# A change to a kernel

A Trainium2 kernel in raw Bass. Each change is traced through the code before it is run; then its result is given, and at the end why.

## The inputs

From the reference program:

~~~python
kernel_name = 'mk_flamingo_gated_d4_seqx_r8_b4f111'
~~~

The reference program's inputs, by name, type and shape:

~~~text
x: float32 [16, 128, 128]
ctx_1024: float32 [16, 128, 128]
mask_BxS2_bk0: bool [16, 128]
mask_Bx1xSxS2_ik1: int32 [16, 1, 128, 128]
mask_Bx1x1xS2_ik0: int32 [16, 1, 1, 128]
g_xattn: float32 [4]
g_ffn: float32 [4]
L0_xattn_ln_x_g: float32 [128]
L0_xattn_ln_x_b: float32 [128]
L0_xattn_ln_l_g: float32 [128]
L0_xattn_ln_l_b: float32 [128]
L0_xattn_q_gamma: float32 [64]
L0_xattn_k_gamma: float32 [64]
L0_xattn_W_q: float32 [128, 128]
L0_xattn_W_kv: float32 [128, 256]
L0_xattn_W_out: float32 [128, 128]
L0_xattn_b_out: float32 [128]
L0_ffn_gate_weight: float32 [16, 128]
L0_ffn_expert_up: float32 [16, 128, 64]
L0_ffn_expert_down: float32 [16, 64, 128]
L0_ffn_shared_up: float32 [128, 256]
L0_ffn_shared_down: float32 [256, 128]
L1_xattn_Wq: float32 [128, 1024]
L1_xattn_Wk: float32 [128, 1024]
L1_xattn_Wv: float32 [128, 1024]
L1_xattn_Wo: float32 [1024, 128]
L1_xattn_bo: float32 [128]
L1_ffn_W_fc: float32 [512, 128]
L1_ffn_b_fc: float32 [512]
L1_ffn_A_fc: float32 [16, 128]
L1_ffn_B_fc: float32 [512, 16]
L1_ffn_W_proj: float32 [128, 512]
L1_ffn_b_proj: float32 [128]
L1_ffn_A_proj: float32 [16, 512]
L1_ffn_B_proj: float32 [128, 16]
L2_xattn_Wq: float32 [128, 128]
L2_xattn_bq: float32 [128]
L2_xattn_Wk: float32 [128, 128]
L2_xattn_bk: float32 [128]
L2_xattn_Wv: float32 [128, 128]
L2_xattn_bv: float32 [128]
L2_xattn_Wo: float32 [128, 128]
L2_xattn_bo: float32 [128]
L2_ffn_gate_w: float32 [8, 128]
L2_ffn_expert_w: float32 [8, 128, 128]
L2_ffn_expert_b: float32 [8, 128]
L2_ffn_combine_w: float32 [128, 128]
L3_xattn_wq: float32 [128, 128]
L3_xattn_bq: float32 [128]
L3_xattn_wk: float32 [128, 128]
L3_xattn_bk: float32 [128]
L3_xattn_wv: float32 [128, 128]
L3_xattn_bv: float32 [128]
L3_xattn_wo: float32 [128, 128]
L3_xattn_bo: float32 [128]
L3_ffn_gate_weight: float32 [32, 128]
L3_ffn_e_score_correction_bias: float32 [32]
L3_ffn_experts_gate_up: float32 [32, 128, 128]
L3_ffn_experts_down: float32 [32, 128, 64]
L3_ffn_shared_gate_w: float32 [128, 128]
L3_ffn_shared_up_w: float32 [128, 128]
L3_ffn_shared_down_w: float32 [128, 128]
~~~

## The kernel

This version passes the check below. Parts that the changes do not touch are left out, as marked.

~~~python
import concourse.bass as bass
from concourse import mybir
from contextlib import ExitStack
F32 = mybir.dt.float32
BF16 = mybir.dt.bfloat16
I32 = mybir.dt.int32
U8 = mybir.dt.uint8
ALU = mybir.AluOpType
ACT = mybir.ActivationFunctionType
AX = mybir.AxisListType
P = 128
NB = 16
T = NB * P
GB = 4
NG = NB // GB
GT = GB * P
LN_EPS = 1e-5
MASKED = -float(2.0 ** 100)
ROUND = 12582912.0
COLS = ["ln_x_g", "ln_x_b", "ln_l_g", "ln_l_b", "q_gamma", "k_gamma", "b_out0", "bo1", "b_proj",
        "bq2", "bk2", "bq3", "bk3"]
COL = {n: i for i, n in enumerate(COLS)}
C_BFC = len(COLS)
# ... lines 24 to 31 stand in the diff
        for j in range(per):
            step(i, j)
    with eng.Fori(first, n_outer) as i:
        for j in range(per):
            step(i, j)
    for j in range(longest_lag):
        step(n_outer, j)
def back(i, j, lag, per, n_outer):
    j -= lag
    while j < 0:
        i, j = i - 1, j + per
    if isinstance(i, int) and not 0 <= i < n_outer:
        return None
    return i, j
def wait_count(eng, sem, n):
    if isinstance(n, int) and n <= 0:
        return
    eng.wait_ge(sem, n)
class Kernel:
    def __init__(self, nc, ctx, dram, out):
        self.nc, self.ctx, self.dram, self.out = nc, ctx, dram, out
        self.psum = ctx.enter_context(nc.psum_tensor("psum", [P, 8, 512], F32))
        self.bank = [self.psum[:, i, :] for i in range(8)]
        sb = self.sb
        self.x = sb("x", [P, T])
        self.xnt = sb("xnt", [P, T])
        self.ctx_tok = sb("ctx_tok", [P, T])
        self.ctxt = sb("ctxt", [P, T])
        self.big = [sb(f"big{i}", [P, T]) for i in range(3)]
        self.negb = sb("negb", [P, T])
        self.mask16 = self.negb[:, 0:T // 2].bitcast(BF16)
        self.ident = sb("ident", [P, P])
        self.headmask8 = sb("headmask8", [P, 16])
        self.headmask64 = sb("headmask64", [P, 2])
# ... lines 66 to 72 stand in the diff
        self.mask3p = sb("mask3p", [96, 2, P], BF16)
        self.cols = sb("cols", [P, NCOL])
        self.rows = sb("rows", [P, NROW])
        self.gate = sb("gate", [P, 8])
        self.gbias = sb("gbias", [P, 8])
        self.mv = sb("mv", [P, NB * 2])
        self.bn = sb("bn", [P, 2 * 6])
        self.x_new = sb("x_new", [P, 2, P])
        self.mv_new = sb("mv_new", [P, 2, 2])
        self.rstd = sb("rstd", [P, 5 * NB])
        self.mask0 = sb("mask0", [P, T], U8)
        self.mask2 = sb("mask2", [P, T], I32)
        self.w = {}
        self.sels = sb("sels", [P, 2048], BF16)
        self.combt = sb("combt", [P, T], BF16)
# ... lines 88 to 94 stand in the diff
        one = self.nc.alloc_semaphore(name)
        self.own.append(one)
        return one
    def stage(self, make, *args, **named):
        self.own = []
        make(self, *args, **named)
        for one in self.own:
            self.nc.gpsimd.sem_clear(one)
        for one in self.cleared:
            self.nc.release_semaphore(one)
        self.cleared = self.own
    def set_full_mask(self, dve, stepped, done):
        dve.tensor_scalar(self.mask16, self.mask2[:, :], 0.0, MASKED, ALU.is_equal, ALU.mult).then_inc(done, 1)
    def full_mask_rows(self, b):
        return self.ident16[:, :], self.mask16[:, b * P:(b + 1) * P]
    def set_key_mask(self, dve, stepped, done):
# ... lines 111 to 122 left out
        dve.sem_inc(done, 1)
    def key_mask_rows(self, b):
        return self.pick[:, b, :], self.mask3p[:, 0, :]
    def col(self, name):
        return self.cols[:, COL[name]:COL[name] + 1]
class Arena:
    def __init__(self, k):
        self.k, self.at = k, 0
    def take(self, words, pattern=None, **sizes):
        a = self.k.work[:, self.at:self.at + words]
        self.at += words
        assert self.at <= 13 * 1024, self.at
        return a.rearrange(pattern, **sizes) if pattern else a
# ... lines 136 to 159 left out
def load_and_constants(k):
# ... lines 161 to 174 left out
    with nc.Block() as block:
        @block.sync
        def _(sp):
            for dst, name in early_loads:
                src = d[name]
                sp.dma_start(dst[:, :], src).then_inc(early, 16)
            sp.dma_start(k.mask0[:, :], d["mask0"].broadcast_to([P, T])).then_inc(k.late[0], 16)
            sp.dma_start(k.ctxt[:, :], d["ctxt"]).then_inc(ctxt_loaded, 16)
# ... lines 183 to 185 left out
        def _(pool):
            pool.memset(k.ident[:, :], 0.0).then_inc(made, 1)
# ... lines 188 to 207 left out
            for part in range(3):
                pool.wait_ge(ones, 8 + part)
                pool.affine_select(out=k.pick[:, :, :], in_=k.pick[:, :, :], compare_op=ALU.not_equal,
                                   fill=1.0, base=-32 * part, pattern=[[-1, NB], [0, P]],
                                   channel_multiplier=1).then_inc(ones, 1)
            pool.wait_ge(made, 8)
            pool.tensor_copy(k.ident16[:, :], k.ident[:, :]).then_inc(ones, 1)
        @block.scalar
        def _(act):
            act.wait_ge(early, 64)
            act.activation(k.gate[:, :], k.rows[:, R_G:R_G + 8], ACT.Tanh).then_inc(tanh_done, 1)
        @block.vector
        def _(dve):
            dve.memset(k.gbias[:, :], 0.0).then_inc(conv, 1)
            dve.wait_ge(tanh_done, 1)
            dve.wait_ge(conv, 1)
            for s, name in k.tail_bias.items():
                dve.tensor_tensor(k.gbias[:, s:s + 1], k.gate[:, s:s + 1], k.col(name), ALU.mult)\
                   .then_inc(conv, 1)
            dve.wait_ge(early, 64)
# ... lines 228 to 234 stand in the diff
            dve.tensor_reduce(k.headmask4[:, :], k.headmask8[:, :].rearrange("p (g i) -> p i g", g=4), AX.X,
                              ALU.add).then_inc(conv, 1)
def load_into_free(k, block, pairs):
    @block.sync
    def _(sp):
        sp.wait_ge(k.late[2], k.late_count[2])
        for dst, src in pairs:
            sp.dma_start(dst[:, :], src).then_inc(k.late[3], 16)
            k.late_count[3] += 16
def normalise(k, tag, src, dst, dst_t=None, gain=None, bias=None, stats=False, twice=False, loads=()):
# ... lines 245 to 247 left out
    mv = k.mv[:, :].rearrange("p (b two) -> p b two", two=2)
    var, std, r, t, r2 = (k.rstd[:, n * NB:(n + 1) * NB] for n in range(5))
    with nc.Block() as block:
# ... lines 251 to 253 left out
        def _(dve):
            done = [0]
            def link(ins):
                done[0] += 1
                ins.then_inc(chain, 1)
                dve.wait_ge(chain, done[0])
            if stats:
                bn = k.work[:, 12 * 1024:12 * 1024 + 6 * NB].rearrange("p (b c) -> p b c", b=NB)
# ... lines 262 to 290 left out
        def _(act):
# ... lines 292 to 296 left out
            if dst_t is not None:
                for g in range(NG):
                    act.wait_ge(turned, g + 1)
                    act.activation(dst_t[:, g * GT:(g + 1) * GT], k.bank[g][:, :], ACT.Identity,
                                   scale=gain if gain is not None else 1.0,
                                   bias=bias if bias is not None else 0.0).then_inc(copied, 1)
# ... lines 303 to 311 left out
def residual(k, dve, sub, b, psum, added, stated, slot, n):
    xb = k.x[:, bass.ds(b * P, P)]
    if sub == 7:
        dve.tensor_tensor(xb, psum, xb, ALU.add).then_inc(added, 1)
        return
    new, bn, mean_var = k.x_new[:, slot, :], k.bn[:, 6 * slot:6 * slot + 6], k.mv_new[:, slot, :]
    dve.tensor_tensor(new, psum, xb, ALU.add).then_inc(added, 1)
    dve.wait_ge(added, n + 1)
    dve.bn_stats(bn, new).then_inc(stated, 1)
    dve.wait_ge(stated, 2 * n + 1)
    dve.tensor_scalar(xb, new, 1.0, None, ALU.mult)
    dve.bn_aggr(mean_var, bn).then_inc(stated, 1)
    dve.wait_ge(stated, 2 * n + 2)
    dve.tensor_scalar(k.mv[:, bass.ds(b * 2, 2)], mean_var, 1.0, None, ALU.mult)
def l0_queries_keys_values(k, lat_t, ctxn_t, qn, kl, kc, v):
    nc, bank = k.nc, k.bank
    a = Arena(k)
    sq = a.take(2 * 3 * P, "p (n c) -> p n c", n=2)
    total, root, inv = (a.take(12, "p (n h) -> p n h", n=2) for _ in range(3))
    normed = a.take(2 * 3 * P, "p (n c) -> p n c", n=2)
    S = {n: k.sem("l0p_" + n) for n in
         ("proj", "sq", "total", "root", "guard", "inv", "scaled", "turn", "copied")}
    wq, wkv = k.w["wq0"], k.w["wkv0"]
    def heads(x):
        return x.rearrange("p (h c) -> p h c", c=64)
    with nc.Block() as block:
# ... lines 338 to 341 left out
        def _(pe):
            pe.wait_ge(k.late[0], k.late_count[0])
            for n in range(NB + 2):
                if n < NB:
                    own, other, s = bank[n % 2], bank[2 + n % 2], slice(n * P, (n + 1) * P)
# ... lines 347 to 416 left out
    nc, bank, sub = k.nc, k.bank, 0
    a = Arena(k)
    qm = a.take(2 * 256, "p (n h c) -> p n h c", n=2, h=2)
    prob = a.take(2 * 512, "p (n c) -> p n c", n=2)
    probt = a.take(2 * 512, "p (n c) -> p n c", n=2)
    nmax = a.take(4, "p (n h) -> p n h", n=2)
    rsum = a.take(4, "p (n h) -> p n h", n=2)
    rinv = a.take(4, "p (n h) -> p n h", n=2)
    on = a.take(P)
    ot = a.take(P)
    yt = a.take(P)
    S = {n: k.sem("l0a_" + n) for n in
         ("qm", "score", "mask", "max", "exp", "turn", "pt", "pv", "inv", "on", "tail1", "ot",
          "proj", "yt", "tail2", "added", "stated")}
    per = 2
    def num(i, j):
        return i * per + j
    tail = Tail(k, S, sub, num, on, ot, yt, k.w["wo0"], 6)
# ... lines 435 to 528 left out
        self.k, self.S, self.sub, self.num = k, S, sub, num
        self.on, self.ot, self.yt, self.wo = on, ot, yt, wo
        self.turned, self.proj, self.back = k.bank[5], k.bank[proj_bank], k.bank[7]
# ... lines 532 to 570 left out
def small_head_attention(k, tag, sub, names, bias_q, bias_k, bv, bo, mask_rows, set_mask, weights_of):
    nc, bank, psum = k.nc, k.bank, k.psum
    a = Arena(k)
    qt = a.take(2 * GT, "p (n c) -> p n c", n=2)
    kt = a.take(2 * GT, "p (n c) -> p n c", n=2)
# ... lines 576 to 578 left out
    prob = a.take(2 * T, "p (n c) -> p n c", n=2)
    probt = a.take(4 * 512, "p (n c) -> p n c", n=4)
    nmax = a.take(2 * 16, "p (n h) -> p n h", n=2)
    rinv = a.take(P)
    ot = a.take(2 * P, "p (n c) -> p n c", n=2)
    bn = a.take(6)
    wq, wk, wv, wo = (k.w[n] for n in names)
    scale = 8.0 ** -0.5
    S = {n: k.sem(f"{tag}_" + n) for n in
         ("setup", "stepped", "zero", "proj", "k", "q", "v", "km", "vp", "score", "max", "sub", "exp", "turn", "pt", "pv",
          "inv", "on", "out", "added", "stated", "xb")}
# ... lines 590 to 597 left out
    with nc.Block() as block:
# ... lines 599 to 601 left out
            def project(g, which, out):
                s = slice(g * GT, (g + 1) * GT)
                if which == 0:
                    mm = pe.matmul(out[:, :], wk[:, :], k.ctxt[:, s], start=True, stop=True)
                elif which == 1:
                    mm = pe.matmul(out[:, :], wq[:, :], k.xnt[:, s], start=True, stop=True)
                else:
                    for b in range(GB):
                        mm = pe.matmul(out[:, b * P:(b + 1) * P],
                                       k.ctxt[:, (g * GB + b) * P:(g * GB + b + 1) * P], wv[:, :],
                                       start=True, stop=True)
                mm.then_inc(S["proj"], 1)
            def score(b):
                c, q = b % 2, qt[:, (b // GB) % 2, (b % GB) * P:(b % GB + 1) * P]
                for half in range(2):
                    if b:
                        pe.wait_ge(S["sub"], 2 * b - 1 + half)
                    for g in (2 * half, 2 * half + 1):
                        lhs, rhs = mask_rows(b)
                        pe.matmul(bank[g][:, :].rearrange("p (i c) -> p i c", i=4), lhs,
                                  rhs.unsqueeze(1).broadcast_to([rhs.shape[0], 4, P]),
                                  start=True, stop=False)
                pe.wait_ge(S["q"], b // GB + 1)
                pe.wait_ge(S["km"], b + 1)
                for g in range(4):
                    r = slice(32 * g, 32 * g + 32)
                    mm = pe.matmul(bank[g][:, :], q[r, :], km[r, c, :, :].rearrange("p i c -> p (i c)"),
                                   start=False, stop=True)
                mm.then_inc(S["score"], 1)
            def turn(b, g):
                n = 4 * b + g
                if g % 2 == 0:
                    pe.wait_ge(S["exp"], 2 * b + g // 2 + 1)
                if n >= 2:
                    pe.wait_ge(S["pt"], n - 1)
                for i in range(4):
                    h = 4 * g + i
                    mm = pe.transpose(bank[4 + g % 2][:, i * P:(i + 1) * P],
                                      prob[:, b % 2, h * P:(h + 1) * P], k.ident[:, :])
                mm.then_inc(S["turn"], 1)
            def gather(b):
                pe.wait_ge(S["vp"], b + 1)
                if b:
                    pe.wait_ge(S["on"], b)
                for g in range(4):
                    pe.wait_ge(S["pt"], 4 * b + g + 1)
                    for i in range(4):
                        r, h = slice(32 * i, 32 * i + 32), 4 * g + i
                        pe.matmul(bank[6][r, 0:P], vp[:, b % 2, h * 32:(h + 1) * 32],
                                  probt[:, g, i * P:(i + 1) * P],
                                  start=(g == 0), stop=False, skip_group_check=True)
                    for i in range(4):
                        r = slice(32 * i, 32 * i + 32)
                        mm = pe.matmul(bank[6][r, P:2 * P], k.ones8[:, g, :],
                                       probt[:, g, i * P:(i + 1) * P],
                                       start=False, stop=(g == 3), skip_group_check=True)
                mm.then_inc(S["pv"], 1)
# ... lines 659 to 691 left out
        def _(pool):
            xv = k.x[:, :].rearrange("p (b c) -> p b c", b=NB)
            pool.memset(vp[:, :, :], 0.0).then_inc(S["zero"], 1)
            for b in range(NB + 1):
# ... lines 696 to 704 left out
                if b:
# ... lines 706 to 712 left out
                    src = vr[:, (m // GB) % 2, (m % GB) * P:(m % GB + 1) * P]
# ... lines 714 to 721 left out
        def _(act):
            def evict(g, which, src):
                if which == 0:
                    act.activation(kt[:, g % 2, :], src[:, :], ACT.Identity, bias=bias_k).then_inc(S["k"], 1)
                elif which == 1:
                    act.activation(qt[:, g % 2, :], src[:, :], ACT.Identity, scale=scale, bias=bias_q)\
                       .then_inc(S["q"], 1)
                else:
                    act.activation(vr[:, g % 2, :], src[:, :], ACT.Copy).then_inc(S["v"], 1)
# ... lines 731 to 733 left out
            for b in range(NB):
                for half in range(2):
                    act.wait_ge(S["sub"], 2 * b + half + 1)
                    p = prob[:, b % 2, half * 1024:(half + 1) * 1024]
                    act.activation(p, p, ACT.Exp).then_inc(S["exp"], 1)
                for g in range(4):
                    act.wait_ge(S["turn"], 4 * b + g + 1)
                    act.activation(probt[:, g, :], bank[4 + g % 2][:, :], ACT.Copy).then_inc(S["pt"], 1)
# ... lines 742 to 745 left out
        def _(dve):
            gate = k.gate[:, sub:sub + 1]
            def residual_of(b):
                xb = k.x[:, b * P:(b + 1) * P]
                dve.wait_ge(S["out"], b + 1)
                dve.scalar_tensor_tensor(out=xb, in0=bank[7][:, 0:P], scalar=gate, in1=xb, op0=ALU.mult,
                                         op1=ALU.add).then_inc(S["added"], 1)
                dve.wait_ge(S["added"], b + 1)
                dve.bn_stats(bn, xb).then_inc(S["stated"], 1)
                dve.wait_ge(S["stated"], 2 * b + 1)
                dve.bn_aggr(k.mv[:, 2 * b:2 * b + 2], bn).then_inc(S["stated"], 1)
            def normalise_of(b):
                dve.wait_ge(S["pv"], b + 1)
                dve.reciprocal(rinv, bank[6][:, P:2 * P]).then_inc(S["inv"], 1)
                dve.wait_ge(S["inv"], b + 1)
                dve.tensor_tensor(ot[:, b % 2, :], bank[6][:, 0:P], rinv, ALU.mult).then_inc(S["on"], 1)
            dve.wait_ge(k.late[weights_of], k.late_count[weights_of])
            set_mask(dve, S["stepped"], S["setup"])
            dve.wait_ge(S["xb"], 1)
            for b in range(NB):
                dve.wait_ge(S["score"], b + 1)
# ... lines 767 to 770 left out
                if b >= 2:
                    dve.wait_ge(S["turn"], 4 * (b - 1))
                for half in range(2):
                    s = psum[:, 2 * half:2 * half + 2, :].rearrange("p n (i c) -> p (n i) c", i=4)
                    dve.wait_ge(S["max"], 2 * b + half + 1)
                    dve.tensor_tensor(prob[:, b % 2, half * 1024:(half + 1) * 1024]
                                      .rearrange("p (h c) -> p h c", c=P), s,
                                      nmax[:, b % 2, 8 * half:8 * half + 8].unsqueeze(2)
                                      .broadcast_to([P, 8, P]), ALU.add).then_inc(S["sub"], 1)
                if b >= 2:
                    residual_of(b - 2)
                if b >= 1:
                    normalise_of(b - 1)
# ... lines 784 to 953 stand in the diff
    a = Arena(k)
    h1 = a.take(2 * GT, "p (n c) -> p n c", n=2)
    h2 = a.take(2 * GT, "p (n c) -> p n c", n=2)
    h3 = a.take(2 * GT, "p (n c) -> p n c", n=2)
    yt = a.take(GT)
    total = a.take(2 * GT, "p (n c) -> p n c", n=2)
    new, bn, mean_var = a.take(GT), a.take(6 * GB, "p (b c) -> p b c", b=GB), a.take(2 * GB)
    S = {n: k.sem(f"{tag}_" + n) for n in
         ("up", "act", "summed", "second", "made_dve", "made_act", "down", "yt", "tail", "added", "stated", "stored")}
# ... lines 963 to 968 left out
    def wait_hidden(eng, g, j):
        if by_dve[j]:
            eng.wait_ge(S["made_dve"], g * NV + sum(by_dve[:j + 1]))
        else:
            eng.wait_ge(S["made_act"], g * (J - NV) + j + 1 - sum(by_dve[:j + 1]))
# ... lines 974 to 976 left out
    with nc.Block() as block:
        @block.tensor
        def _(pe):
            def step(i, j):
# ... lines 981 to 991 left out
                if one_down and (at := back(i, j, 2, J, NG)) and at[1] == J - 1:
                    pe.wait_ge(S["summed"], (at[0] + 1) * (J - 1))
                    wait_count(pe, S["yt"], at[0])
                    pe.matmul(bank[6][:, :], tiles[0][4], total[:, (J - 1) % 2, :], start=True,
                              stop=True).then_inc(S["down"], 1)
                if not one_down and (at := back(i, j, 2, J, NG)):
                    n, m = at[0] * J + at[1], at[1] % 2
                    wait_hidden(pe, *at)
                    if at[1] == 0:
                        wait_count(pe, S["yt"], at[0])
                    pe.matmul(bank[6][:, :], tiles[at[1]][4], h3[:, m, :], start=(at[1] == 0),
                              stop=(at[1] == J - 1)).then_inc(S["down"], 1)
                if (at := back(i, j, 3, J, NG)) and at[1] == J - 1:
                    pe.wait_ge(S["yt"], at[0] + 1)
                    wait_count(pe, S["added"], at[0])
# ... lines 1007 to 1009 left out
                    mm.then_inc(S["tail"], 1)
            peeled(pe, NG, J, step, 3)
        @block.scalar
        def _(act):
            def step(i, j):
                if (at := back(i, j, 2, J, NG)) and at[1] == J - 1:
                    act.wait_ge(S["down"], (at[0] + 1) * (1 if one_down else J))
                    wait_count(act, S["tail"], at[0])
                    act.activation(yt, bank[6][:, :], ACT.Identity, scale=k.gate[:, sub:sub + 1],
                                   bias=k.gbias[:, sub:sub + 1]).then_inc(S["yt"], 1)
                if at := back(i, j, 0, J, NG):
                    n, m = at[0] * J + at[1], at[1] % 2
                    _, bias, _, sel, _ = tiles[at[1]]
                    act.wait_ge(S["up"], n + 1)
                    if by_dve[at[1]]:
                        wait_last_hidden(act, at)
                        act.activation(h1[:, m, :], bank[m][:, :], function,
                                       bias=bias if bias is not None else 0.0).then_inc(S["act"], 1)
                    else:
                        wait_count(act, S["down"], n + 1 - free(at[1]))
                        act.activation(h3[:, m, :], bank[m][:, :], function,
                                       bias=bias if bias is not None else 0.0)\
                           .then_inc(S["made_act"], 1)
            peeled(act, NG, J, step, 3)
        @block.vector
        def _(dve):
            experts = sum(t[3] is not None for t in tiles)
            def step(i, j):
                if at := back(i, j, 0, J, NG):
# ... lines 1039 to 1050 left out
                    elif by_dve[t]:
# ... lines 1052 to 1059 left out
                        else:
                            src = bank[4 + m] if sel is not None else bank[2 + m]
# ... lines 1062 to 1078 left out
                        dve.tensor_tensor(xg, bank[7][:, :], xg, ALU.add).then_inc(S["added"], 1)
                    else:
                        dve.tensor_tensor(new, bank[7][:, :], xg, ALU.add).then_inc(S["added"], 1)
# ... lines 1082 to 1109 left out
def route(k, tag, E, groups, top_groups, top, kind, gate_w, rbias=None, factor=1.0, width=64,
          weights_of=0):
    nc, bank = k.nc, k.bank
# ... lines 1113 to 1115 left out
    def take():
        return a.take(TE, "p (t e) -> p t e", t=NB)
# ... lines 1118 to 1126 left out
    S = {n: k.sem(f"{tag}_" + n) for n in
         ("logit", "st", "turn", "chain", "exp", "parts", "turn2", "comb", "sel")}
    with nc.Block() as block:
# ... lines 1130 to 1166 left out
        def _(dve):
            done = [0]
            def link(ins):
                done[0] += 1
                ins.then_inc(S["chain"], 1)
                dve.wait_ge(S["chain"], done[0])
# ... lines 1173 to 1187 left out
            def choose(chosen, val, n, count, same, spare):
# ... lines 1189 to 1196 left out
                src, o = same, 1
                while o < n:
# ... lines 1199 to 1201 left out
                    src, o, spare = dst, 2 * o, spare[::-1]
# ... lines 1203 to 1259 left out
def prepare_l1(k):
    nc, bank = k.nc, k.bank
# ... lines 1262 to 1267 left out
    with nc.Block() as block:
        @block.vector
        def _(dve):
            done = [0]
            def link(ins):
                done[0] += 1
# ... lines 1274 to 1280 stand in the diff
                   .then_inc(peaked, 1)
            dve.wait_ge(reduced, 1)
            link(dve.tensor_reduce(turned_max, bank[2][0:2, 0:P], AX.X, ALU.max))
            dve.tensor_scalar(spread[0:2, :], k.ident[0:2, 0:2], turned_max, None, ALU.mult)\
# ... lines 1285 to 1301 left out
        def _(pe):
# ... lines 1303 to 1309 left out
            pe.transpose(bank[2][0:2, 0:P], peak, k.ident[:, :]).then_inc(reduced, 1)
# ... lines 1311 to 1313 left out
def build(nc, dram, out, stages=8):
    ctx = ExitStack()
    with ctx:
# ... lines 1317 to 1329 left out
        if stages > 1:
            k.stage(normalise, "n1", k.x, k.xn, k.xnt)
            k.stage(route, "r0", 16, 4, 2, 4, "sigmoid", w["gate0"][:, :], factor=2.5, width=64)
            tiles = [(cut("up0", j), None, None, k.sels[:, j * P:(j + 1) * P], cut("down0", j))
                     for j in range(8)]
            tiles += [(cut("sup0", j), None, None, None, cut("sdown0", j)) for j in range(2)]
            k.stage(feed_forward, "f0", 1, tiles, ACT.Silu)
        g3u3 = [(w["g3"], dram["g3"]), (w["u3"], dram["u3"])]
# ... lines 1338 to 1345 stand in the diff
                     for j in range(4)]
            k.stage(feed_forward, "f1", 3, tiles, ACT.Gelu)
        if stages > 4:
            k.stage(normalise, "n4", k.x, k.xn, k.xnt)
            k.stage(small_head_attention, "a2", 4, ("wq2", "wk2", "wv2", "wo2"), k.col("bq2"), k.col("bk2"),
                    k.rows[:, R_BV2:R_BV2 + P], k.gated_bo[:, 0, :], k.full_mask_rows, k.set_full_mask, 2)
# ... lines 1352 to 1376 left out
def layout(i):
# ... lines 1378 to 1399 left out
        "wo1": tiles(a["L1_xattn_Wo"]),
# ... lines 1401 to 1415 left out
    cols = [a["L0_xattn_ln_x_g"], a["L0_xattn_ln_x_b"], a["L0_xattn_ln_l_g"], a["L0_xattn_ln_l_b"],
            np.concatenate([a["L0_xattn_q_gamma"]] * 2), np.concatenate([a["L0_xattn_k_gamma"]] * 2),
            a["L0_xattn_b_out"], a["L1_xattn_bo"], a["L1_ffn_b_proj"],
            a["L2_xattn_bq"], a["L2_xattn_bk"], a["L3_xattn_bq"], a["L3_xattn_bk"]]
    cols += list(a["L1_ffn_b_fc"].reshape(4, P)) + list(a["L2_ffn_expert_b"])
# ... lines 1421 to 1427 stand in the diff
    import numpy as np
    import concourse.bacc as bacc
    from concourse.bass_utils import run_bass_kernel_spmd
    nc = bacc.Bacc("TRN2", target_bir_lowering=False, num_devices=1)
# ... lines 1432 to 1439 left out
~~~

## The check

Each version is built for the chip and then run in the instruction-level simulator with its race detector on. The run must end, and the outputs must be finite and agree with the reference within bounds. A version can fail by a data race, a semaphore race, a deadlock, NaN or inf, wrong values, a read of memory that it has not written, or a refusal by the build. The simulator fills memory that was never written with NaN and refuses most reads of bytes that still belong to an earlier tile.

## Change 1, to the kernel above

~~~diff
--- before.py
+++ after.py
@@ -24,8 +24,8 @@
 C_EB = C_BFC + 4
 NCOL = C_EB + 8
 R_G, R_BV2, R_BV3, R_SB = 0, 8, 8 + P, 8 + 2 * P
-R_BO2, R_BO3 = R_SB + 32, R_SB + 32 + P
-NROW = R_BO3 + P
+R_BO2, R_BO3, R_BO1 = R_SB + 32, R_SB + 32 + P, R_SB + 32 + 2 * P
+NROW = R_BO1 + P
 def peeled(eng, n_outer, per, step, longest_lag):
     first = 1 + -(-longest_lag // per)
     for i in range(first):
@@ -66,7 +66,7 @@
         self.headmask4 = sb("headmask4", [P, 4])
         self.ones8 = sb("ones8", [P, 4, 32])
         self.ident16 = sb("ident16", [P, P], BF16)
-        self.gated_bo = sb("gated_bo", [P, 2, P])
+        self.gated_bo = sb("gated_bo", [P, 3, P])
         self.pick = sb("pick", [96, NB, P], BF16)
         self.mask3i = sb("mask3i", [96, P], I32)
         self.mask3f = sb("mask3f", [96, 2, P])
@@ -88,7 +88,7 @@
         self.own, self.cleared = [], []
         self.work = sb("work", [P, 13 * 1024])
         self.xn = self.work[:, 0:T]
-        self.tail_bias = {0: "b_out0", 2: "bo1", 3: "b_proj"}
+        self.tail_bias = {0: "b_out0", 3: "b_proj"}
     def sb(self, name, shape, dt=F32):
         return self.ctx.enter_context(self.nc.sbuf_tensor(name, shape, dt))
     def sem(self, name):
@@ -228,7 +228,7 @@
             dve.tensor_scalar(k.col("q_gamma"), k.col("q_gamma"), 0.125, None, ALU.mult).then_inc(conv, 1)
             for name in ("bq2", "bq3"):
                 dve.tensor_scalar(k.col(name), k.col(name), 8.0 ** -0.5, None, ALU.mult).then_inc(conv, 1)
-            for n, (row, sub) in enumerate(((R_BO2, 4), (R_BO3, 6))):
+            for n, (row, sub) in enumerate(((R_BO2, 4), (R_BO3, 6), (R_BO1, 2))):
                 dve.tensor_scalar(k.gated_bo[:, n, :], k.rows[:, row:row + P], k.gate[:, sub:sub + 1], None,
                                   ALU.mult).then_inc(conv, 1)
             dve.wait_ge(made, 8)
@@ -784,170 +784,244 @@
             residual_of(NB - 2)
             normalise_of(NB - 1)
             residual_of(NB - 1)
-def wide_attention(k, tag, q_src, k_src, v_src, out_t=None):
-    nc, bank, sub = k.nc, k.bank, 2
+def wide_attention(k, tag, out_t):
+    nc, bank, psum, sub = k.nc, k.bank, k.psum, 2
     a = Arena(k)
-    vs = a.take(2 * P, "p (n c) -> p n c", n=2)
-    qk = a.take(2 * 512, "p (n c) -> p n c", n=2)
-    v = a.take(4 * 256, "p (n c) -> p n c", n=4)
-    prob = a.take(2 * 512, "p (n h c) -> p n h c", n=2, h=4)
-    probt = a.take(2 * 512, "p (n c) -> p n c", n=2)
-    ot = a.take(2 * 256, "p (n c) -> p n c", n=2)
-    nmax = a.take(8, "p (n h) -> p n h", n=2)
-    rsum = a.take(8, "p (n h) -> p n h", n=2)
-    rinv = a.take(8, "p (n h) -> p n h", n=2)
-    yt = a.take(P)
+    qt = a.take(2 * 1024, "p (n c) -> p n c", n=2)
+    kt = a.take(2 * 1024, "p (n c) -> p n c", n=2)
+    v = a.take(2 * 1024, "p (n c) -> p n c", n=2)
+    prob = a.take(2 * 2048, "p (n h c) -> p n h c", n=2, h=16)
+    probt = a.take(4 * 512, "p (n c) -> p n c", n=4)
+    nmax = a.take(32, "p (n h) -> p n h", n=2)
+    rsum = a.take(32, "p (n h) -> p n h", n=2)
+    rinv = a.take(32, "p (n h) -> p n h", n=2)
+    bn = a.take(6)
+    ot = k.big[2][:, :].rearrange("p (n c) -> p n c", n=2)
+    wq, wk, wv, wo = (k.w[n] for n in ("wq1", "wk1", "wv1", "wo1"))
     S = {n: k.sem(f"{tag}_" + n) for n in
-         ("vs", "projqk", "projv", "qk", "v", "score", "max", "exp", "inv", "norm", "turn", "pt",
-          "pv", "ot", "out", "done", "yt", "tail", "added", "stated")}
-    wq, wk, wv, wo = (k.w[n] for n in ("wq1", "wk1", "wv1", "wo1"))
-    CH = 4
-    per, outer = 2 * CH, NB // 2
-    def seq(i, j):
-        return i * 2 + j // CH
+         ("xb", "fill", "fillv", "kq", "v", "score", "max", "sub", "exp", "sum", "inv", "norm", "turn",
+          "pt", "pv", "ot", "out", "read", "stated")}
+    U = 2 * NB
+    def tokens(u):
+        return slice((u % NB) * P, (u % NB + 1) * P)
+    def q_src(u):
+        return (k.xnt if u < NB else out_t)[:, tokens(u)]
+    def k_src(u):
+        return (k.ctxt if u < NB else out_t)[:, tokens(u)]
+    def v_src(u):
+        return (k.ctxt if u < NB else k.xnt)[:, tokens(u)]
     with nc.Block() as block:
         @block.tensor
         def _(pe):
-            def step(i, j):
-                if at := back(i, j, 0, per, outer):
-                    n, b, c = at[0] * per + at[1], seq(*at), at[1] % CH
-                    wait_count(pe, S["qk"], n)
-                    for t in range(2):
-                        w = slice((2 * c + t) * P, (2 * c + t + 1) * P)
-                        pe.matmul(bank[0][:, t * P:(t + 1) * P], wq[:, w], q_src[:, bass.ds(b * P, P)],
-                                  start=True, stop=True)
-                        mm = pe.matmul(bank[0][:, (2 + t) * P:(3 + t) * P], wk[:, w],
-                                       k_src[:, bass.ds(b * P, P)], start=True, stop=True)
-                    mm.then_inc(S["projqk"], 1)
-                    wait_count(pe, S["v"], n)
-                    pe.wait_ge(S["vs"], b + 1)
-                    pe.matmul(bank[1][:, 0:256], vs[:, at[1] // CH, :], wv[:, c * 256:(c + 1) * 256],
-                              start=True, stop=True).then_inc(S["projv"], 1)
-                if at := back(i, j, 1, per, outer):
-                    n, m = at[0] * per + at[1], at[1] % 2
-                    pe.wait_ge(S["qk"], n + 1)
-                    wait_count(pe, S["exp"], n * 4)
-                    for t in range(2):
-                        for half in range(2):
-                            r, c = 64 * half, t * P
-                            mm = pe.matmul(bank[2 + half][:, c:c + P],
-                                           qk[r:r + 64, m, t * P:(t + 1) * P],
-                                           qk[r:r + 64, m, (2 + t) * P:(3 + t) * P],
-                                           start=True, stop=True)
-                    mm.then_inc(S["score"], 1)
-                if at := back(i, j, 2, per, outer):
-                    n, m = at[0] * per + at[1], at[1] % 2
-                    pe.wait_ge(S["norm"], n + 1)
-                    wait_count(pe, S["pt"], n)
-                    for h in range(4):
-                        mm = pe.transpose(bank[4][:, h * P:(h + 1) * P], prob[:, m, h, :],
-                                          k.ident[:, :])
+            def fill(u, n, out):
+                w, src = (wk, k_src(u)) if n < 2 else (wq, q_src(u))
+                for c in range(4):
+                    at = (n % 2) * 512 + c * P
+                    mm = pe.matmul(out[:, c * P:(c + 1) * P], w[:, at:at + P], src, start=True, stop=True)
+                mm.then_inc(S["fill"], 1)
+            def fill_values(u, j, out):
+                pe.matmul(out[:, :], v_src(u), wv[:, j * 512:(j + 1) * 512], start=True, stop=True)\
+                  .then_inc(S["fillv"], 1)
+            def score(u, half):
+                if u:
+                    pe.wait_ge(S["sub"], 2 * u - 1 + half)
+                pe.wait_ge(S["kq"], 4 * u + 4)
+                for c in range(4):
+                    for r in range(2):
+                        rows, at = slice(64 * r, 64 * r + 64), half * 512 + c * P
+                        mm = pe.matmul(bank[2 * half + r][:, c * P:(c + 1) * P], qt[rows, u % 2, at:at + P],
+                                       kt[rows, u % 2, at:at + P], start=True, stop=True)
+                mm.then_inc(S["score"], 1)
+            def turn(u, half):
+                pe.wait_ge(S["norm"], 2 * u + half + 1)
+                for t in (2 * half, 2 * half + 1):
+                    if t == 0:
+                        pe.wait_ge(S["v"], 2 * u + 2)
+                    elif t == 1 and u:
+                        pe.wait_ge(S["ot"], 2 * u)
+                    elif t > 1:
+                        pe.wait_ge(S["pt"], 4 * u + t - 1)
+                    for n in range(4):
+                        c, r = 2 * t + n // 2, n % 2
+                        mm = pe.transpose(bank[4 + t % 2][:, n * P:(n + 1) * P],
+                                          prob[:, u % 2, 8 * half + 4 * r + c % 4, :], k.ident[:, :])
                     mm.then_inc(S["turn"], 1)
-                if at := back(i, j, 3, per, outer):
-                    n, m = at[0] * per + at[1], at[1] % 2
-                    pe.wait_ge(S["pt"], n + 1)
-                    pe.wait_ge(S["v"], n + 1)
-                    wait_count(pe, S["ot"], n)
-                    for t in range(2):
-                        for half in range(2):
-                            h, slot = 2 * t + half, 2 * half + t
-                            mm = pe.matmul(bank[6][64 * half:64 * half + 64, t * P:(t + 1) * P],
-                                           v[:, at[1] % 4, h * 64:(h + 1) * 64],
-                                           probt[:, m, slot * P:(slot + 1) * P], start=True, stop=True)
-                    mm.then_inc(S["pv"], 1)
-                if at := back(i, j, 4, per, outer):
-                    n, b, c, m = at[0] * per + at[1], seq(*at), at[1] % CH, at[1] % 2
-                    pe.wait_ge(S["ot"], n + 1)
-                    if c == 0:
-                        wait_count(pe, S["yt" if out_t is None else "done"], b)
-                    for t in range(2):
-                        w = slice((2 * c + t) * P, (2 * c + t + 1) * P)
-                        mm = pe.matmul(bank[7][:, 0:P], wo[:, w], ot[:, m, t * P:(t + 1) * P],
-                                       start=(c == 0 and t == 0), stop=(c == CH - 1 and t == 1))
-                    mm.then_inc(S["out"], 1)
-                if out_t is None and (at := back(i, j, 5, per, outer)) and at[1] % CH == CH - 1:
-                    b = seq(*at)
-                    pe.wait_ge(S["yt"], b + 1)
-                    wait_count(pe, S["added"], b)
-                    pe.transpose(bank[5][:, 0:P], yt, k.ident[:, :]).then_inc(S["tail"], 1)
-            peeled(pe, outer, per, step, 6)
+            def gather(u, half):
+                out = bank[6 - half]
+                pe.wait_ge(S["pt"], 4 * u + 2 * half + 2)
+                if half == 0:
+                    pe.wait_ge(S["v"], 2 * u + 2)
+                    if u:
+                        pe.wait_ge(S["ot"], 2 * u - 1)
+                else:
+                    pe.wait_ge(S["pt"], 4 * u + 4)
+                for c in range(4):
+                    t, n = 2 * half + c // 2, 2 * (c % 2)
+                    for r in range(2):
+                        h = 2 * (4 * half + c) + r
+                        mm = pe.matmul(out[64 * r:64 * r + 64, c * P:(c + 1) * P],
+                                       v[:, u % 2, h * 64:(h + 1) * 64],
+                                       probt[:, t, (n + r) * P:(n + r + 1) * P], start=True, stop=True)
+                mm.then_inc(S["pv"], 1)
+            def project(u):
+                pe.wait_ge(S["ot"], 2 * u + 2)
+                if u + 1 < U:
+                    pe.wait_ge(S["v"], 2 * u + 3)
+                for c in range(8):
+                    one, other = wo[:, c * P:(c + 1) * P], ot[:, u % 2, c * P:(c + 1) * P]
+                    if u >= NB:
+                        one, other = other, one
+                    mm = pe.matmul(bank[7][:, 0:P], one, other, start=(c == 0), stop=(c == 7))
+                mm.then_inc(S["out"], 1)
+            for n in range(4):
+                fill(0, n, bank[4 + n])
+            for u in range(U + 2):
+                ahead = u + 1 < U
+                if u < U:
+                    score(u, 0)
+                if u >= 2:
+                    project(u - 2)
+                if u < U:
+                    score(u, 1)
+                if ahead:
+                    if u >= 2:
+                        pe.wait_ge(S["read"], u - 1)
+                    elif u == 1:
+                        pe.wait_ge(S["v"], 1)
+                    fill(u + 1, 0, bank[7])
+                if 1 <= u <= U:
+                    turn(u - 1, 0)
+                if ahead:
+                    pe.wait_ge(S["kq"], 4 * u + 5)
+                    fill(u + 1, 1, bank[7])
+                if 1 <= u <= U:
+                    turn(u - 1, 1)
+                if ahead:
+                    pe.wait_ge(S["kq"], 4 * u + 6)
+                    fill(u + 1, 2, bank[7])
+                if 1 <= u <= U:
+                    gather(u - 1, 0)
+                if ahead:
+                    pe.wait_ge(S["kq"], 4 * u + 7)
+                    fill(u + 1, 3, bank[7])
+                if 1 <= u <= U:
+                    gather(u - 1, 1)
+                if u < U:
+                    if ahead:
+                        pe.wait_ge(S["kq"], 4 * u + 8)
+                    else:
+                        pe.wait_ge(S["read"], u - 1)
+                    fill_values(u, 0, bank[7])
+                    if u:
+                        pe.wait_ge(S["pt"], 4 * u - 1)
+                    fill_values(u, 1, bank[4])
         @block.gpsimd
         def _(pool):
-            def step(i, j):
-                if j % CH == 0:
-                    b, c = seq(i, j), j // CH
-                    wait_count(pool, S["projv"], (b - 1) * CH)
-                    pool.tensor_copy(vs[:, c, :], v_src[:, bass.ds(b * P, P)]).then_inc(S["vs"], 1)
-            peeled(pool, outer, per, step, 0)
+            xv = k.x[:, :].rearrange("p (b c) -> p b c", b=NB)
+            pool.tensor_tensor(xv, xv, k.gated_bo[:, 2, :].unsqueeze(1).broadcast_to([P, NB, P]), ALU.add)\
+                .then_inc(S["xb"], 1)
+            for u in range(U):
+                for half in range(2):
+                    pool.wait_ge(S["inv"], 2 * u + half + 1)
+                    h = slice(8 * half, 8 * half + 8)
+                    pool.tensor_tensor(prob[:, u % 2, h, :], prob[:, u % 2, h, :],
+                                       rinv[:, u % 2, h].unsqueeze(2).broadcast_to([P, 8, P]), ALU.mult)\
+                        .then_inc(S["norm"], 1)
         @block.scalar
         def _(act):
-            def step(i, j):
-                if at := back(i, j, 0, per, outer):
-                    n = at[0] * per + at[1]
-                    act.wait_ge(S["projv"], n + 1)
-                    wait_count(act, S["pv"], n - 3)
-                    act.activation(v[:, at[1] % 4, :], bank[1][:, 0:256], ACT.Copy).then_inc(S["v"], 1)
-                if at := back(i, j, 2, per, outer):
-                    n, m = at[0] * per + at[1], at[1] % 2
-                    act.wait_ge(S["turn"], n + 1)
-                    wait_count(act, S["pv"], n - 1)
-                    act.activation(probt[:, m, :], bank[4][:, :], ACT.Copy).then_inc(S["pt"], 1)
-                if at := back(i, j, 1, per, outer):
-                    n, m = at[0] * per + at[1], at[1] % 2
-                    act.wait_ge(S["max"], n + 1)
-                    wait_count(act, S["turn"], n - 1)
-                    for h in range(4):
-                        c = (h % 2) * P
-                        act.activation(prob[:, m, h, :], bank[2 + h // 2][:, c:c + P], ACT.Exp,
-                                       bias=nmax[:, m, h:h + 1],
-                                       accum_out=rsum[:, m, h:h + 1]).then_inc(S["exp"], 1)
-                if out_t is None and (at := back(i, j, 4, per, outer)) and at[1] % CH == CH - 1:
-                    b = seq(*at)
-                    act.wait_ge(S["out"], (b + 1) * CH)
-                    wait_count(act, S["tail"], b)
-                    act.activation(yt, bank[7][:, 0:P], ACT.Identity, scale=k.gate[:, sub:sub + 1],
-                                   bias=k.gbias[:, sub:sub + 1]).then_inc(S["yt"], 1)
-            peeled(act, outer, per, step, 5)
+            def evict(u, n, src):
+                act.wait_ge(S["fill"], 4 * u + n + 1)
+                at = slice((n % 2) * 512, (n % 2) * 512 + 512)
+                if n < 2:
+                    act.activation(kt[:, u % 2, at], src[:, :], ACT.Copy).then_inc(S["kq"], 1)
+                else:
+                    act.activation(qt[:, u % 2, at], src[:, :], ACT.Copy, scale=0.125).then_inc(S["kq"], 1)
+            def exponential(u, half):
+                act.wait_ge(S["sub"], 2 * u + half + 1)
+                p = prob[:, u % 2, 8 * half:8 * half + 8, :]
+                act.activation(p, p, ACT.Exp).then_inc(S["exp"], 1)
+            def keep_turned(u, t):
+                act.wait_ge(S["turn"], 4 * u + t + 1)
+                act.activation(probt[:, t, :], bank[4 + t % 2][:, :], ACT.Copy).then_inc(S["pt"], 1)
+            def keep_gathered(u, half):
+                act.wait_ge(S["pv"], 2 * u + half + 1)
+                act.activation(ot[:, u % 2, half * 512:(half + 1) * 512], bank[6 - half][:, :], ACT.Copy)\
+                   .then_inc(S["ot"], 1)
+            for n in range(4):
+                evict(0, n, bank[4 + n])
+            for u in range(U + 1):
+                ahead, behind = u + 1 < U, u >= 1
+                if u < U:
+                    exponential(u, 0)
+                if ahead:
+                    evict(u + 1, 0, bank[7])
+                if behind:
+                    keep_turned(u - 1, 0)
+                    keep_turned(u - 1, 1)
+                if ahead:
+                    evict(u + 1, 1, bank[7])
+                if behind:
+                    keep_turned(u - 1, 2)
+                    keep_turned(u - 1, 3)
+                if ahead:
+                    evict(u + 1, 2, bank[7])
+                if u < U:
+                    exponential(u, 1)
+                if behind:
+                    keep_gathered(u - 1, 0)
+                if ahead:
+                    evict(u + 1, 3, bank[7])
+                if behind:
+                    keep_gathered(u - 1, 1)
+                if u < U:
+                    for j, src in enumerate((bank[7], bank[4])):
+                        act.wait_ge(S["fillv"], 2 * u + j + 1)
+                        act.activation(v[:, u % 2, j * 512:(j + 1) * 512], src[:, :], ACT.Copy)\
+                           .then_inc(S["v"], 1)
         @block.vector
         def _(dve):
-            def step(i, j):
-                if at := back(i, j, 0, per, outer):
-                    n, m = at[0] * per + at[1], at[1] % 2
-                    dve.wait_ge(S["projqk"], n + 1)
-                    wait_count(dve, S["score"], n - 1)
-                    dve.tensor_copy(qk[:, m, :], bank[0][:, :]).then_inc(S["qk"], 1)
-                if at := back(i, j, 1, per, outer):
-                    n, m = at[0] * per + at[1], at[1] % 2
-                    dve.wait_ge(S["score"], n + 1)
-                    wait_count(dve, S["exp"], (n - 1) * 4)
-                    dve.tensor_reduce(nmax[:, m, :].rearrange("p (half t) -> p half t", half=2),
-                                      k.psum[:, 2:4, 0:256]
-                                      .rearrange("p half (t c) -> p half t c", t=2),
-                                      AX.X, ALU.max, negate=True).then_inc(S["max"], 1)
-                if at := back(i, j, 3, per, outer):
-                    n, m = at[0] * per + at[1], at[1] % 2
-                    dve.wait_ge(S["pv"], n + 1)
-                    wait_count(dve, S["out"], n - 1)
-                    dve.tensor_copy(ot[:, m, :], bank[6][:, 0:256]).then_inc(S["ot"], 1)
-                if at := back(i, j, 1, per, outer):
-                    n, m = at[0] * per + at[1], at[1] % 2
-                    dve.wait_ge(S["exp"], (n + 1) * 4)
-                    dve.reciprocal(rinv[:, m, :], rsum[:, m, :]).then_inc(S["inv"], 1)
-                    dve.wait_ge(S["inv"], n + 1)
-                    dve.tensor_tensor(prob[:, m, :, :], prob[:, m, :, :],
-                                      rinv[:, m, :].unsqueeze(2).broadcast_to([P, 4, P]), ALU.mult)\
-                       .then_inc(S["norm"], 1)
-                if (at := back(i, j, 4, per, outer)) and at[1] % CH == CH - 1 and out_t is not None:
-                    b = seq(*at)
-                    dve.wait_ge(S["out"], (b + 1) * CH)
-                    dve.scalar_tensor_tensor(out=out_t[:, bass.ds(b * P, P)], in0=bank[7][:, 0:P],
-                                             scalar=k.col("bo1"), in1=k.xnt[:, bass.ds(b * P, P)],
-                                             op0=ALU.add, op1=ALU.add).then_inc(S["done"], 1)
-                if (at := back(i, j, 5, per, outer)) and at[1] % CH == CH - 1 and out_t is None:
-                    b = seq(*at)
-                    dve.wait_ge(S["tail"], b + 1)
-                    residual(k, dve, sub, b, bank[5][:, 0:P], S["added"], S["stated"], 0, b)
-            peeled(dve, outer, per, step, 6)
+            def maximum(u, half):
+                dve.wait_ge(S["score"], 2 * u + half + 1)
+                s = psum[:, 2 * half:2 * half + 2, :].rearrange("p n (i c) -> p (n i) c", i=4)
+                h = slice(8 * half, 8 * half + 8)
+                dve.tensor_reduce(nmax[:, u % 2, h], s, AX.X, ALU.max, negate=True).then_inc(S["max"], 1)
+                if u >= 2:
+                    dve.wait_ge(S["turn"], 4 * (u - 2) + 2 * half + 2)
+                dve.wait_ge(S["max"], 2 * u + half + 1)
+                dve.tensor_tensor(prob[:, u % 2, h, :], s,
+                                  nmax[:, u % 2, h].unsqueeze(2).broadcast_to([P, 8, P]), ALU.add)\
+                   .then_inc(S["sub"], 1)
+            def total(u, half):
+                h = slice(8 * half, 8 * half + 8)
+                dve.wait_ge(S["exp"], 2 * u + half + 1)
+                dve.tensor_reduce(rsum[:, u % 2, h], prob[:, u % 2, h, :], AX.X, ALU.add).then_inc(S["sum"], 1)
+                dve.wait_ge(S["sum"], 2 * u + half + 1)
+                dve.reciprocal(rinv[:, u % 2, h], rsum[:, u % 2, h]).then_inc(S["inv"], 1)
+            def finish(u):
+                b = u % NB
+                dve.wait_ge(S["out"], u + 1)
+                if u < NB:
+                    dve.scalar_tensor_tensor(out=out_t[:, tokens(u)], in0=bank[7][:, 0:P], scalar=k.col("bo1"),
+                                             in1=k.xnt[:, tokens(u)], op0=ALU.add, op1=ALU.add)\
+                       .then_inc(S["read"], 1)
+                    return
+                xb = k.x[:, tokens(u)]
+                dve.scalar_tensor_tensor(out=xb, in0=bank[7][:, 0:P], scalar=k.gate[:, sub:sub + 1], in1=xb,
+                                         op0=ALU.mult, op1=ALU.add).then_inc(S["read"], 1)
+                dve.wait_ge(S["read"], u + 1)
+                dve.bn_stats(bn, xb).then_inc(S["stated"], 1)
+                dve.wait_ge(S["stated"], 2 * b + 1)
+                dve.bn_aggr(k.mv[:, 2 * b:2 * b + 2], bn).then_inc(S["stated"], 1)
+            dve.wait_ge(S["xb"], 1)
+            for u in range(U + 2):
+                if u < U:
+                    maximum(u, 0)
+                if u >= 2:
+                    finish(u - 2)
+                if u < U:
+                    maximum(u, 1)
+                    total(u, 0)
+                    total(u, 1)
 def feed_forward(k, tag, sub, tiles, function, one_down=False):
     nc, bank = k.nc, k.bank
     J = len(tiles)
@@ -1274,7 +1348,6 @@
                 ins.then_inc(chain, 1)
                 dve.wait_ge(chain, done[0])
             dve.wait_ge(k.late[1], k.late_count[1])
-            link(dve.tensor_scalar(k.w["wq1"][:, :], k.w["wq1"][:, :], 0.125, None, ALU.mult))
             dve.memset(ones, 1.0)
             for n, w in enumerate((wfc, wproj)):
                 dve.tensor_reduce(peak[:, n:n + 1], w[:, :], AX.X, ALU.max, apply_absolute_value=True)\
@@ -1338,8 +1411,7 @@
         if stages > 2:
             k.stage(prepare_l1)
             k.stage(normalise, "n2", k.x, k.xn, k.xnt, loads=g3u3)
-            k.stage(wide_attention, "a1", k.xnt, k.ctxt, k.ctxt, k.big[0])
-            k.stage(wide_attention, "b1", k.big[0], k.big[0], k.xnt)
+            k.stage(wide_attention, "ab1", k.big[0])
         if stages > 3:
             k.stage(normalise, "n3", k.x, k.xn, k.xnt)
             tiles = [(cut("wfc", j), k.cols[:, C_BFC + j:C_BFC + j + 1], None, None, cut("wproj", j))
@@ -1421,7 +1493,7 @@
     d["cols"] = np.ascontiguousarray(np.stack(cols, axis=1))
     gates = np.stack([a["g_xattn"], a["g_ffn"]], axis=1).reshape(8)
     row = np.concatenate([gates, a["L2_xattn_bv"], a["L3_xattn_bv"], a["L3_ffn_e_score_correction_bias"],
-                          a["L2_xattn_bo"], a["L3_xattn_bo"]])
+                          a["L2_xattn_bo"], a["L3_xattn_bo"], a["L1_xattn_bo"]])
     d["rows"] = np.ascontiguousarray(np.broadcast_to(row, (P, NROW)))
     return {n: np.ascontiguousarray(v) for n, v in d.items()}
 def kernel(**inputs):
~~~

### Trace

1. The hunks in order.
   - `R_BO1` is added and `NROW` grows by 128.
   - `gated_bo` goes from 2 to 3 slots.
   - `tail_bias` drops key 2.
   - The gated-bias loop gains `(R_BO1, 2)`, one more `conv` increment.
   - `wide_attention` is rewritten. It has 32 units `u`, banks 0-3 for scores, banks 4/5 for turns, 6/5 for gathers, bank 7 for fills, values and projection, and `ot` in `big[2]`.
   - The 0.125 scaling of `wq1` is removed from `prepare_l1`.
   - Two stage calls become one, and `row` gains `L1_xattn_bo`.

2. Constants. `R_BO1 = R_SB + 32 + 2P` follows R_BO3, matching the order of `row`. `conv` loses one `tail_bias` increment and gains one; the only printed wait on it is `wait_ge(conv, 1)`. `gbias` column 2 stays 0, and the new stage does not use it. SBUF grows by 512 B for `rows` and 512 B for `gated_bo`. The full total cannot be formed, because the weight allocations are left out.

3. Arena: 3·2048 + 4096 + 2048 + 3·32 + 6 = 12390 words, below 13312. `ot` takes `big[2]`, 2048 words. Whether `g3` or `u3` lives there is in left-out lines.

4. Does the head layout agree? Score tile c of a half, row half r, lands in `bank[2*half + r]` column c, so it becomes prob index 8·half+4r+c. `turn` with c=2t+n//2, r=n%2 reads `8*half + 4*r + c % 4`, which is the same index. `gather` uses t=2·half+c//2 and slot 2(c%2)+r, with values of head 2(4·half+c)+r. Its output sits on rows 64r of column tile c, which is the feature order that `wo` tiles expect. The 0.125 moved to the `qt` eviction. For u≥16, `project` swaps its operands and gives tokens on partitions, as `x` needs. The added x bias is gate·bo1, so the values agree.

5. Startup on PE. `fill(0, n)` writes banks 4-7 and ACT evicts them to kq=4. `score(0,0)` waits kq≥4. `fill(1,0,bank7)` follows, with bank 7 already read at kq 4. Then kq≥5, 6, 7 gate fills 1-3, and kq≥8 gates `fill_values(0,0,bank7)`. At u=1, `v≥1` gates `fill(2,0)`. Each is the count of the last reader of bank 7.

6. Middle trip u=5, banks 4-6.
   - `fill_values(5,1,bank4)` waits pt≥19, which is `keep_turned(4,2)`, bank 4's last reader.
   - `turn(4,0)` with t=0 waits v≥10, the copy of `fill_values(4,1)`; t=1 waits ot≥8, `keep_gathered(3,1)`, which read bank 5.
   - t=2 and t=3 wait pt≥17 and 18, the copies two turns earlier.
   - `gather(4,0)` waits ot≥7 for bank 6; `gather(4,1)` waits pt≥20, so bank 5's turn is copied.
   These pair up.

7. SBUF slots. `prob(u)` is rewritten after turn≥4(u-2)+2·half+2, the half's two turns. The same wait covers `rinv`, since those turns followed `norm`. `ot(u)` is written after pv of unit u, and PE issues that gather after `project(u-2)`. The Trainium skill's tensor engine page says MATMULs start and complete in program order, so the old slot is free. `v`, `kt`, `qt` and `probt` follow the same pattern. `out_t` block 0 is read by `fill(16,0)` at trip 15, after read≥14; block 15 is read by `fill(31,0)` after read≥29, and 16 suffices. Closed.

8. Could the engines cycle? At u=5, PE's fill needs read≥4, from `finish(3)`. DVE reaches that after `maximum(5,0)`, which needs `score(5,0)`, already issued. `finish(3)` needs out 4, issued between the scores. PE's `turn(4,1)` needs norm 10, from `total(4,1)` at DVE trip 4. ACT's `exponential(5,1)` needs `maximum(5,1)`, which needs `score(5,1)` and turn≥16, both earlier. ACT evictions 0-3 alternate with PE fills in matching order. No cycle appears.

9. Bank 7 around projection in steady state. `project(u-2)` at trip u waits `S["v"] >= 2(u-2)+3 = 2u-1`, the copy of `fill_values(u-1,0,bank7)`. The preceding projection's reader was covered at trip u-1 by `wait_ge(S["read"], u-2)` before `fill(u,0)`. The protection against the DVE reader thus comes from the intervening fill or value matmul.

10. Last trips, U=32. At u=31 `ahead` is false, so PE waits read≥30 (`finish(29)`), then `fill_values(31,0,bank7)`. At u=32, `project(30)` waits ot≥62 and v≥63 and writes bank 7, giving out=31. The rest of trip 32 is `turn(31,0)`, `turn(31,1)`, `gather(31,0)`, `gather(31,1)`; no fill or `read` wait runs. At u=33, `project(31)` runs `pe.wait_ge(S["ot"], 2*u+2)`, which is ot≥64. Its `if u + 1 < U` is 32<32, false, so there is no second wait. It writes `bank[7][:, 0:P]` with `start=(c == 0)`.

11. Who reads the same columns? `finish(30)` on DVE: `wait_ge(S["out"], 31)`, then `in0=bank[7][:, 0:P]`, raising `read` to 31. Does any chain carry that completion to `project(31)`?
    - ot 64 is ACT's `keep_gathered(31,1)`, from pv 64.
    - That rests on turns of unit 31 and norm 63, 64 from Pool.
    - Those rest on inv 63, 64 from `total(31,*)`, DVE trip 31.
    `finish(30)` belongs to DVE trip 32, after `total(31,1)`. No increment from `finish(30)` or later reaches PE, ACT or Pool. PE's largest `read` wait is 30.

12. So the write of bank 7 by `project(31)` and the DVE read by `finish(30)` are unordered, on the same bank and all quadrants. The Trainium skill's PSUM page calls a TensorE write against a VectorE read on one bank and quadrant a collision with wrong reads. In time, turns and gathers of unit 31 lie between, so values may survive, but that is delay and not ordering.

13. Remaining places. Pool adds gated bias to `x` before any DVE access through `xb≥1`. Pool touches only SBUF. `bn` is reused by DVE alone, with `stated` waits between stats and aggregate. Each semaphore has one incrementing engine. Operand shapes fit one bank per matmul.

14. The values trace right and no deadlock appears. The one definite gap is the last projection, which omits read≥31 before reusing bank 7. It is present on every schedule, so a race detector working from ordering should report it. The unseen placement of `g3`/`u3` stays open and does not carry the verdict. The forecast is a data race on PSUM bank 7.

Verdict before the run: it fails with a data race (chance of passing: 7 in 100).

### Result

The version failed with a data race.

~~~text
PsumBankConflict: PSUM bank conflict (core 0): PE WRITE(psum) and the earlier DVE READ(psum) both use PSUM bank 7, partitions 0-31, and nothing orders them: the earlier instruction is DVE instruction #907 and engine PE is only synchronized with DVE instructions through #906.
Prior Instruction I-7927 : DVE TensorScalarPtr wait:S[ab1_out]>=31 out=[dt.float32@x_set+1792:[[2048, 128], [1, 128]]] in=[dt.float32@psum_set+3584:[[4096, 128], [1, 128]], dt.float32@gate_set+2:[[8, 128], [1, 1]], dt.float32@x_set+1792:[[2048, 128], [1, 128]]] op0=AluOpType.mult reverse0=False op1=AluOpType.add reverse1=False apply_transpose=False is_tensor_scalar_addr=False is_scalar_tensor_tensor=True is_tensor_tensor_scan=False negate_second_output=False  update:S[ab1_read]++1
Current Instruction I-6198 :  PE Matmult wait:S[ab1_ot]>=64 out=[dt.float32@psum_set+3584:[[4096, 128], [1, 128]]] in=[dt.float32@w_wo1_set:[[1024, 128], [1, 128]], dt.float32@big2_set+1024:[[2048, 128], [1, 128]]] start_tensor_calc=True stop_tensor_calc=False tile_size=(128, 128) tile_position=(0, 0) 
~~~

## Trying a fix

Steps 10 to 12 found it. DVE #907, waiting `ab1_out` >= 31 and reading x block 14 (offset 1792), is `finish(30)`; PE's write at `ab1_ot` >= 64 is `project(31)`, which must wait for `read` 31, the count `finish(30)` raises.

~~~diff
--- before.py
+++ after.py
@@ -868,4 +868,6 @@
                 if u + 1 < U:
                     pe.wait_ge(S["v"], 2 * u + 3)
+                else:
+                    pe.wait_ge(S["read"], u)
                 for c in range(8):
                     one, other = wo[:, c * P:(c + 1) * P], ot[:, u % 2, c * P:(c + 1) * P]
~~~

Only u=31 takes the new branch and waits `read` >= 31. `finish(30)` supplies it after `out` 31 from `project(30)`, already issued, so no cycle forms; increment 32 follows `project(31)` and cannot race the wait. Earlier projections keep their `v` wait. Left is what the stop hid: the last `finish`, later stages, final values and the unseen home of `g3` and `u3`. The values traced right, so a pass is likely. Chance of passing: 90 in 100.

The patched version passed the check.

The pass confirms that `else: pe.wait_ge(S["read"], u)` was the only order missing for this check. It cures the fault: read 31 comes from `finish(30)` itself. Only u=31 takes the branch, so the one overlap given up is `project(31)` beside `finish(30)`, and the rewrite stays whole. The home of `g3` and `u3` remains unseen, and the patched version was not run on a chip.

## Why change 1 failed

A PE write and a DVE read of one PSUM bank in the same 32-partition quadrant need an ordering chain, whatever work lies between them in time. The simulator reports a missing chain, and the Trainium skill's PSUM page asks for a semaphore guard by bank and quadrant.

Before the change, each first projection matmul of a block ran `wait_count(pe, S["yt" if out_t is None else "done"], b)`, a wait on the previous reader's own count. The rewrite left that to the fills and values between projections, which stop before the last one.

A chip is exposed too: only the time that unit 31's turns and gathers take keeps `project(31)` off the bank while `finish(30)` reads it.

The trace in hindsight. The verdict and its data race on bank 7 were right. Steps 10 to 12 decided it: the loop was run to its last trip, and the count in the remaining wait was walked back to its source. Step 9 had already named what protects the steady state.

Step 3 left the placement of `g3` and `u3` open on left-out lines. The patched version keeps `ot` in `big[2]` and passes, so the check did not object to it. Step 2's open sum, total SBUF, is settled as well, since the failing version and the patched version both built.

To carry over. When a software-pipelined loop protects a shared PSUM bank through waits attached to interleaved work, run the epilogue trips where that work stops, and check that each write to the bank there is still ordered after the previous reader, by a wait on that reader's own increment or on a later increment that follows from it.
